# A change to a kernel

A Trainium2 kernel in raw Bass. Each change is traced through the code before it is run; then its result is given, and at the end why.

## The inputs

From the reference program:

~~~python
kernel_name = 'mk_conv_seq_d1_conv_nchw256_r4_8e952e'
~~~

The reference program's inputs, by name, type and shape:

~~~text
x: float32 [32, 64, 16, 16]
L0_conv_dw0_w: float32 [64, 1, 3, 3]
L0_conv_dw0_s: float32 [64]
L0_conv_dw0_b: float32 [64]
L0_conv_f0_w1: float32 [128, 64, 1, 1]
L0_conv_f0_s1: float32 [128]
L0_conv_f0_b1: float32 [128]
L0_conv_f0_w2: float32 [64, 128, 1, 1]
L0_conv_f0_s2: float32 [64]
L0_conv_f0_b2: float32 [64]
L0_conv_wq: float32 [64, 64]
L0_conv_wkv: float32 [128, 64]
L0_conv_pos: float32 [1, 49, 64]
L0_conv_scale_p: float32 [1, 1, 64]
L0_conv_dwc_w: float32 [16, 1, 5, 5]
L0_conv_dwc_b: float32 [16]
L0_conv_proj_w: float32 [64, 64]
L0_conv_proj_b: float32 [64]
L0_conv_dw1_w: float32 [64, 1, 3, 3]
L0_conv_dw1_s: float32 [64]
L0_conv_dw1_b: float32 [64]
L0_conv_f1_w1: float32 [128, 64, 1, 1]
L0_conv_f1_s1: float32 [128]
L0_conv_f1_b1: float32 [128]
L0_conv_f1_w2: float32 [64, 128, 1, 1]
L0_conv_f1_s2: float32 [64]
L0_conv_f1_b2: float32 [64]
~~~

## The kernel

This version passes the check below. Parts that the changes do not touch are left out, as marked.

~~~python
from contextlib import ExitStack
import numpy as np
import concourse.bass as bass
from concourse import mybir
F32 = mybir.dt.float32
BF16 = mybir.dt.bfloat16
ALU = mybir.AluOpType
ACT = mybir.ActivationFunctionType
AX_X = mybir.AxisListType.X
B, C, HW, HID = 32, 64, 16, 128
NH, HD, WR = 4, 16, 7
PX = HW * HW
NG = 8
GP = 2
GC = GP * PX
# ... lines 16 to 28 stand in the diff
def columns(table):
    at, out = 0, {}
# ... lines 31 to 36 left out
def shape_constants():
    c = np.zeros((128, CTOT), np.float32)
    def put(name):
# ... lines 40 to 45 stand in the diff
    n_band = tok // HW * WR + tok % HW - WR * wx
    pair, low = tok // 64, tok % 64
    bot_ok = low >= 32
    n_bot = (low // HW - 2) * WR + tok % HW - WR * wx
    same = wx[:, None] == wx[None]
# ... lines 51 to 68 left out
    for dy in range(5):
        for dx in range(5):
# ... lines 71 to 75 left out
    for y in range(WR):
        for dx in range(5):
            for x_out in range(HW):
                x_in = x_out + dx - 2
# ... lines 80 to 82 left out
class Count:
    def __init__(self, sem):
        self.sem, self.n = sem, 0
    def mark(self, ins):
        ins.then_inc(self.sem, 1)
# ... lines 88 to 101 stand in the diff
            return ctx.enter_context(nc.sbuf_tensor(name, list(shape), dt))
        def sem(name):
            return ctx.enter_context(nc.semaphore(name))
        ps = ctx.enter_context(nc.psum_tensor("ps", [128, 8 * 512], F32))
        def bank(k, n=1):
            return ps[:, 512 * k:512 * (k + n)]
        P_DW, P_H, P_QK, P_V = 0, 1, 3, 6
        cst = sb("cst", 128, CTOT)
        wts = sb("wts", 128, WTOT)
        def cc(name, p=128):
            a, b = CCOL[name]
            return cst[0:p, a:b]
        def ww(name, p=128):
# ... lines 115 to 128 stand in the diff
        wqk = sb("wqk_bd", 128, 4, C)
        wv = sb("wv_bd", 128, 2, C)
        projt = sb("projt", 128, 2, C)
        projc = sb("projc", 128, 1)
# ... lines 133 to 141 left out
        padr = sb("padr", 96, C)
# ... lines 143 to 153 left out
        vband = sb("vband", 128, NG, 8, C)
        vbot = sb("vbot", 128, NG, 2, C)
# ... lines 156 to 162 stand in the diff
        y = sb("y", 128, NG, GC)
        w1s = y[:, NG - 1, 0:256].rearrange("p (s n) -> p s n", s=2)
# ... lines 165 to 167 left out
        tbot = sb("tbot", 128, HD, 128)
        fmband = sb("fmband", TOK, NG * 8, C)
# ... lines 170 to 178 stand in the diff
        sq_ready, t3_ready, s6_ready = sem("sq_ready"), sem("t3_ready"), sem("s6_ready")
        ratio_ready, foc_ready, kf_ready = sem("ratio_ready"), sem("foc_ready"), sem("kf_ready")
        v_ready, vm_ready = sem("v_ready"), sem("vm_ready")
        kv_ps, kv_ready, ks_ps, prod_ready, q2_ready = sem("kv_ps"), sem("kv_ready"), sem("ks_ps"), sem("prod_ready"), sem("q2_ready")
        qt_ps, qt_ready, y_ps, y_ready = sem("qt_ps"), sem("qt_ready"), sem("y_ps"), sem("y_ready")
        fm_ps, fm_ready = sem("fm_ps"), sem("fm_ready")
        tp_ps, ysum_ready, pj_ps = sem("tp_ps"), sem("ysum_ready"), sem("pj_ps")
        stored = sem("stored")
# ... lines 187 to 240 stand in the diff
            eng.memset(projt[:, :, :], 0.0).then_inc(zeroed, 1)
            eng.memset(ones[:, :], 1.0).then_inc(zeroed, 1)
            eng.memset(tbot[:, :, :], 0.0).then_inc(zeroed, 1)
            eng.wait_ge(c_in, 16)
            def cubes(g):
                eng.wait_ge(sq_ready, g + 1)
                eng.wait_ge(tk_ready, g + 1)
                if g >= 2:
                    eng.wait_ge(q2_ready, g - 1)
                eng.tensor_tensor(t3[:, g % 2, :, :], sq[:, :, :], tqk[:, g % 2, :, :], ALU.mult).then_inc(t3_ready, 1)
            def halves2(g):
                if g >= 1:
                    eng.wait_ge(ratio_ready, g)
                eng.wait_ge(sq_ready, g + 1)
                halves = sq[:, :, :].rearrange("p t (s c) -> p (t s) c", c=C)
                eng.tensor_tensor(half2[:, :, :], halves[:, :, 0:C // 2], halves[:, :, C // 2:C], ALU.add).then_inc(half2_ready, 1)
            def halves6(g):
                eng.wait_ge(s6_ready, g + 1)
                halves = s6[:, :, :].rearrange("p t (s c) -> p (t s) c", c=C)
                eng.tensor_tensor(halves[:, :, 0:C // 2], halves[:, :, 0:C // 2], halves[:, :, C // 2:C], ALU.add).then_inc(half6_ready, 1)
            def mask_band(g):
# ... lines 262 to 268 left out
            def mask_bot(g):
                eng.wait_ge(v_ready, 2 * (g + 1))
                if g >= 1:
                    eng.wait_ge(kv_ps, g)
                for w in range(6):
# ... lines 274 to 336 stand in the diff
                    eng.wait_ge(h_ps, 2 * m + a + 1)
                    if m >= 2 and a == 0:
                        eng.wait_ge(f_ps, m - 1)
                    eng.activation(hid[:, m % 2, a, :], bank(P_H + a), ACT.Relu,
                                   bias=ww(f"f{s}b1")).then_inc(h_ready, 1)
            def take_v(g):
                eng.wait_ge(v_ps, g + 1)
                eng.activation(vband[:, g, :, :], ps[:, 512 * P_V:512 * P_V + 512].rearrange("p (s c) -> p s c", c=C),
                               ACT.Copy).then_inc(v_ready, 1)
                eng.activation(vbot[:, g, :, :], ps[:, 512 * P_V + 512:512 * P_V + 640].rearrange("p (s c) -> p s c", c=C),
                               ACT.Copy).then_inc(v_ready, 1)
            def squares(g):
                eng.wait_ge(tq_ready, g + 1)
                eng.wait_ge(tk_ready, g + 1)
                if g >= 1:
                    eng.wait_ge(ratio_ready, g)
                eng.activation(sq[:, :, :], tqk[:, g % 2, :, :], ACT.Square).then_inc(sq_ready, 1)
            def sixth(g):
                eng.wait_ge(t3_ready, g + 1)
                if g >= 1:
                    eng.wait_ge(ratio_ready, g)
                eng.activation(s6[:, :, :], t3[:, g % 2, :, :], ACT.Square).then_inc(s6_ready, 1)
            def ratio(g):
                eng.wait_ge(ratio_ready, g + 1)
                eng.activation(foc[:, g % 2, :], nrm[:, 3, :], ACT.Sqrt).then_inc(foc_ready, 1)
            def take_qt(g):
                eng.wait_ge(qt_ps, g + 1)
                eng.activation(qt[:, :, :], bank(P_V).rearrange("p (j n) -> p j n", j=GP), ACT.Copy).then_inc(qt_ready, 1)
            def take_kv(g):
# ... lines 366 to 368 left out
                src = ps[:, 512 * P_QK:512 * P_QK + 1536].rearrange("p (k n) -> p k n", k=3)[:, :, 0:384]
# ... lines 370 to 372 left out
                last.then_inc(kv_ready, 1)
            def take_y(g):
                eng.wait_ge(y_ps, g + 1)
                eng.activation(y[:, g, :], bank(P_V + 1), ACT.Copy).then_inc(y_ready, 1)
            def take_fm(c):
                eng.wait_ge(fm_ps, c + 1)
                half, part = chunk(c)
                if part < 4:
                    src = bank(FM_BANK[c])[0:TOK].rearrange("p (d s h) -> p s d h", d=4, h=NH)
                    dst = fmband[:, 32 * half:32 * half + 32, 16 * part:16 * part + 16]
                else:
                    src = bank(FM_BANK[c]).rearrange("p (d s h) -> p s d h", d=HD, h=NH)
                    dst = fmbot[:, 8 * half:8 * half + 8, :]
                eng.activation(dst.rearrange("p s (d h) -> p s d h", h=NH), src, ACT.Copy).then_inc(fm_ready, 1)
            def take_matrix(qs):
                for q in qs:
                    eng.wait_ge(matrix_ps, q + 1)
# ... lines 390 to 401 stand in the diff
                p = slice(64 * a, 64 * a + 64)
                for s in range(2):
                    eng.activation(w1t[p, s, a, :], bank(3)[p, 128 * s:128 * s + 128], ACT.Copy)
            eng.activation(w2t[:, :, :], bank(3)[:, 256:384].rearrange("p (s c) -> p s c", s=2), ACT.Copy)
            for a in range(2):
                p = slice(64 * a, 64 * a + 64)
                eng.activation(wv[p, a, :], bank(4)[p, 0:64], ACT.Copy)
                last = eng.activation(projt[p, a, :], bank(4)[p, 64:128], ACT.Copy)
            last.then_inc(blocks, 1)
# ... lines 411 to 418 stand in the diff
            eng.wait_ge(pos_ps, 1)
            for t in range(NT):
                k = t // 4
                last = eng.activation(pose[:, t, :], bank(5)[:, 256 + 64 * k:320 + 64 * k], ACT.Copy)
            last.then_inc(pos_read, 1)
# ... lines 424 to 492 stand in the diff
                s = m // NG
                for a in range(2):
                    eng.wait_ge(h_ready, 2 * m + a + 1)
                    last = eng.matmul(dw_bank(m)[64 * a:64 * a + 64], w2t[:, s, :], hid[:, m % 2, a, :], start=True, stop=True)
                last.then_inc(f_ps, 1)
            def by_token(g, o, w, n):
                for t in range(4):
                    at = PX * (t % 2) + TOK * (t // 2)
                    eng.matmul(ps[:, o + n * t:o + n * t + n], x2[:, g, at:at + 128], w, start=True, stop=True)
                for j in range(GP):
                    at = PX * j + PX - 64
# ... lines 504 to 506 left out
            def project_qk(g):
# ... lines 508 to 510 left out
                eng.wait_ge(res_ready, g + 1)
                if g >= 2:
                    eng.wait_ge(kv_ready, g - 1)
                by_token(g, 512 * P_QK, wqk[:, :, :].rearrange("p s c -> p (s c)"), 2 * TC).then_inc(qk_ps, 1)
            def pad_sums():
                eng.wait_ge(pads_focused, 1)
                eng.wait_ge(h_ready, 2)
                eng.matmul(bank(P_H)[0:96, 0:64], cc("pad_sum", 49), kpad[:, 5, :], start=True, stop=True).then_inc(pads_ps, 1)
            def project_v(g):
                if g == 0:
                    eng.wait_ge(band_matrix, 4)
                else:
                    eng.wait_ge(prod_ready, g)
                by_token(g, 512 * P_V, wv[:, :, :].rearrange("p s c -> p (s c)"), TC).then_inc(v_ps, 1)
# ... lines 525 to 565 left out
            def attend(g):
                eng.wait_ge(kv_ready, g + 1)
                eng.wait_ge(qt_ready, g + 1)
                for j in range(GP):
                    for wy in range(3):
                        for wx in range(3):
                            slot = (6 * j + 3 * wy + wx if wy < 2 else 12 + 3 * j + wx)
                            ry, rx = slice(WR * wy, min(WR * wy + WR, HW)), slice(WR * wx, min(WR * wx + WR, HW))
                            for a in range(2):
                                p = slice(64 * a, 64 * a + 64)
                                src = qt[p, j, :].rearrange("p (h w) -> p h w", w=HW)[:, ry, rx]
                                dst = ps[p, 512 * (P_V + 1) + PX * j:512 * (P_V + 1) + PX * j + PX]
                                dst = dst.rearrange("p (h w) -> p h w", w=HW)[:, ry, rx]
                                last = eng.matmul(dst, kv[p, slot, :], src, start=True, stop=True)
                last.then_inc(y_ps, 1)
            def window_conv(c):
# ... lines 582 to 589 stand in the diff
                if part < 4:
                    for d in range(4):
# ... lines 592 to 595 left out
                else:
                    for dc in range(HD):
                        last = eng.matmul(out_ps[:, 32 * dc:32 * dc + 32], tbot[:, dc, :],
                                          vbot[:, gs, :, NH * dc:NH * dc + NH].rearrange("p g s h -> p (g s) h"),
# ... lines 600 to 609 stand in the diff
                    b, j = divmod(t, 2)
                    s = 8 * g + 2 * t
                    last = eng.transpose(v[:, j, TOK * b:TOK * b + TOK],
                                         fmband[:, s:s + 2, :].rearrange("p s c -> p (s c)"), cc("ident", TOK)[:, 0:TOK])
# ... lines 614 to 625 stand in the diff
                eng.transpose(bank(3)[:, 128 * s:128 * s + 128], w1s[:, s, :], ident)
            for s in range(2):
# ... lines 628 to 630 left out
            eng.transpose(bank(4)[:, 64:128], ww("proj", 64), cc("ident", 64)[:, 0:64]).then_inc(vp_ps, 1)
# ... lines 632 to 636 left out
            eng.wait_ge(zeroed, 6)
            eng.transpose(bank(5)[:, 0:128], wqks[:, :], ident)
            eng.matmul(bank(5)[:, 128:192], ones[:, :], dinv[:, :], start=True, stop=True).then_inc(inv_ps, 1)
# ... lines 640 to 649 left out
            eng.wait_ge(blocks, 1)
# ... lines 651 to 657 left out
                last = eng.matmul(bank(5)[:, 256 + 64 * k:320 + 64 * k], cc("pos_sel", 49)[:, 128 * k:128 * k + 128],
                                  kpad[:, 0, :], start=True, stop=True)
# ... lines 660 to 674 stand in the diff
                if 0 <= g2:
                    turn_q(g2)
                ffn2(n)
                for k in FM_SLOTS.get(n, []):
# ... lines 679 to 759 stand in the diff
                eng.wait_ge(qk_ps, g + 1)
                if g >= 2:
                    eng.wait_ge(t3_ready, g - 1)
                src = ps[:, 512 * P_QK:512 * P_QK + 1280].rearrange("p (t n) -> p t n", t=NT)
# ... lines 764 to 766 left out
            def k_raw(g):
# ... lines 768 to 770 left out
                src = ps[:, 512 * P_QK:512 * P_QK + 1280].rearrange("p (t n) -> p t n", t=NT)
                eng.tensor_tensor(kraw[:, :, :].rearrange("p t (a c) -> p t a c", a=2),
                                  src[:, :, TC:2 * TC].rearrange("p t (a c) -> p t a c", a=2),
                                  pose[:, :, :].unsqueeze(2).broadcast_to([128, NT, 2, C]), ALU.add).then_inc(kraw_ready, 1)
            def k_t(g):
# ... lines 776 to 782 left out
            def norm2(g):
                eng.wait_ge(half2_ready, g + 1)
                step.mark(eng.tensor_reduce(nrm[:, 0, :], half2[:, :, :], AX_X, ALU.add))
            def norm6(g):
                eng.wait_ge(half6_ready, g + 1)
                link(eng.tensor_reduce(nrm[:, 1, :], s6[:, :, :].rearrange("p t (s c) -> p (t s) c", c=C)[:, :, 0:C // 2], AX_X, ALU.add))
                link(eng.reciprocal(nrm[:, 2, :], nrm[:, 1, :]))
                eng.tensor_tensor(nrm[:, 3, :], nrm[:, 0, :], nrm[:, 2, :], ALU.mult).then_inc(ratio_ready, 1)
# ... lines 791 to 793 left out
            def k_focus(g):
                eng.wait_ge(foc_ready, g + 1)
                if g >= 1:
                    eng.wait_ge(kv_ps, g)
                eng.tensor_tensor(kf[:, :, :].rearrange("p t (a c) -> p t a c", a=2),
                                  t3[:, g % 2, :, TC:2 * TC].rearrange("p t (a c) -> p t a c", a=2),
                                  ratio_of(g, 1, C), ALU.mult).then_inc(kf_ready, 1)
            def q_dot(g):
                eng.wait_ge(ks_ps, g + 1)
                o = 512 * P_V
                eng.tensor_tensor(q2[:, :, :], ps[:, o:o + 640].rearrange("p (t n) -> p t n", t=NT),
                                  t3[:, g % 2, :, 0:TC], ALU.mult).then_inc(prod_ready, 1)
            def q_scale(g):
# ... lines 807 to 816 left out
            def q_final(g):
                eng.wait_ge(dve_step, step.den)
# ... lines 819 to 824 left out
            def add_fm(g):
                eng.wait_ge(tp_ps, g + 1)
                eng.wait_ge(y_ready, g + 1)
                eng.tensor_tensor(y[:, g, :], y[:, g, :], turn_bank(g), ALU.add).then_inc(ysum_ready, 1)
# ... lines 829 to 848 stand in the diff
            last.then_inc(scaled, 1)
# ... lines 850 to 856 stand in the diff
            link(eng.reciprocal(sp[:, 5:6], sp[:, 5:6]))
# ... lines 858 to 861 left out
            link(eng.scalar_tensor_tensor(sp[:, 7:8], ww("scale"), 0.0, sp[:, 6:7], ALU.max, ALU.add))
# ... lines 863 to 870 stand in the diff
                eng.tensor_copy(wqk[p, a:a + 3:2, :], bank(5)[p, 0:128].rearrange("p (s c) -> p s c", s=2))
            link(eng.tensor_copy(bc[:, :], bank(5)[:, 128:192]))
            eng.tensor_tensor(kpad[:, 0, :], ww("pos", 49), bc[0:49, :], ALU.mult).then_inc(pos_ready, 1)
# ... lines 874 to 880 stand in the diff
            link(eng.tensor_reduce(kpn[:, 0:1], kpad[:, 3, :], AX_X, ALU.add))
# ... lines 882 to 884 left out
            link(eng.reciprocal(kpn[:, 1:2], kpn[:, 1:2]))
# ... lines 886 to 892 stand in the diff
            def copy_bottom_matrix():
                eng.wait_ge(band_matrix, 4)
                eng.tensor_copy(tbot[32:64, :, 32:64], tband[0:32, :, 0:32])
# ... lines 896 to 902 stand in the diff
                for rest in ((32, 64), (64,)):
                    for at in rest:
                        p = slice(at, at + 32)
                        link(eng.tensor_tensor(padr[p, :], padr[p, :], padrhs[p, 0, :], ALU.subtract))
                        link(eng.tensor_copy(padrhs[p, 0, :], padr[p, :]))
# ... lines 908 to 980 stand in the diff
    f = {k.replace("L0_conv_", ""): np.ascontiguousarray(v) for k, v in inputs.items()}
# ... lines 982 to 985 left out
    def put(name, value, times=1):
        a, b = WCOL[name]
        value = value.reshape(value.shape[0], -1)
        for k in range(times):
            n = value.shape[0]
            w[n * k:n * k + n, a:a + value.shape[1]] = value
        return w[:, a:b]
    def put_twice(name, value):
        a, b = WCOL[name]
        n = value.shape[1]
# ... lines 996 to 1003 stand in the diff
        put(f"f{s}b2", f[f"f{s}_b2"], 2)
# ... lines 1005 to 1022 left out
~~~

## The check

Each version is built for the chip and then run in the instruction-level simulator with its race detector on. The run must end, and the outputs must be finite and agree with the reference within bounds. A version can fail by a data race, a semaphore race, a deadlock, NaN or inf, wrong values, a read of memory that it has not written, or a refusal by the build. The simulator fills memory that was never written with NaN and refuses most reads of bytes that still belong to an earlier tile. The race detector takes semaphore waits and drains, with what follows from them, as order. Queue order serves between TensorE's matmuls and transposes, except in the row-tile case below; on another engine it does not order a compute instruction's write after an earlier compute instruction's read, whatever the distance. It also counts as data races, when nothing orders them, two engines on one PSUM bank and 32-partition quadrant, reads included; two matmuls from different row tiles of one tiling mode into one bank and quadrant; and two Pool instructions in which different Q7 cores both read or both write the same 16 partitions, the cores being counted from each operand's start partition. A wait on an engine's compute instruction covers its earlier compute instructions. Most reads of SBUF or PSUM bytes last written under another tensor's name are refused, padding included.

## Change 1, to the kernel above

~~~diff
--- before.py
+++ after.py
@@ -16,13 +16,13 @@
 TOK = WR * HW
 NT = 5
 TC = 2 * C
-PITCH = HW + 1
-PROWS = 2 * HW + 1
-PADDED = 3 + (PROWS + 2) * PITCH
+GAP = PX + HW
+RING = 3
+TILES = 4
 EPS = 1e-6
-CONSTS = [("ident", 128), ("mask_band", 128), ("mask_bot", 128), ("head_mask", NH),
+CONSTS = [("ident", 128), ("eye3", 32), ("mask_band", 128), ("mask_bot", 128), ("head_mask", NH),
           ("win_band", 3), ("win_bot", 6), ("pos_sel", 256), ("pad_sum", 96), ("pad_of", 256), ("s1", WR * 35)]
-WEIGHTS = [("dw0w", 9), ("dw0s", 1), ("dw0b", 1), ("dw1w", 9), ("dw1s", 1), ("dw1b", 1),
+WEIGHTS = [("dw0w", 6), ("dw0s", 2), ("dw0b", 1), ("dw1w", 6), ("dw1s", 2), ("dw1b", 1),
            ("f0b1", 1), ("f0s1", 1), ("f0b2", 1), ("f0s2", 1), ("f1b1", 1), ("f1s1", 1), ("f1b2", 1), ("f1s2", 1),
            ("scale", 1), ("dwcb", 1), ("projb", 1), ("dwcw", 16), ("pos", 64),
            ("w1_0", 128), ("w1_1", 128), ("w2_0", 128), ("w2_1", 128), ("wqk", 128), ("wv", 128), ("proj", 128)]
@@ -40,6 +40,7 @@
         a, b = CCOL[name]
         return c[:, a:b]
     put("ident")[:] = np.eye(128)
+    put("eye3")[0:96] = np.tile(np.eye(32), (3, 1))
     tok = np.arange(128)
     band_ok = tok < TOK
     wx = np.minimum(tok % HW // WR, 2)
@@ -88,14 +89,7 @@
         self.n += 1
         return self.n
 def window_block_kernel(nc, x, weights, consts, s2_in, out):
-    TAP_ORDER = [0, 2, 6, 8]
-    PE_TAPS = [TAP_ORDER[:k] for k in (2, 3, 1, 1, 1, 2, 1, 1, 3, 3, 1, 2, 3, 3, 3, 3)]
-    TAPS = [[t for t in range(9) if t not in PE_TAPS[m]] for m in range(2 * NG)]
-    POOLED = [3, 4, 10, 11]
-    def first_on_vector(m):
-        return 2 if m in POOLED else 1
-    MOST = [max(map(len, PE_TAPS[:NG])), max(map(len, PE_TAPS[NG:]))]
-    x_v = x.rearrange("(g j a) c h w -> g (a c) j (h w)", j=GP, a=2)
+    x_v = x.rearrange("(g i) (e c) h w -> g c (i e) (h w)", i=2 * GP, e=2)
     out_v = out.rearrange("(g j a) c h w -> g (a c) j (h w)", j=GP, a=2)
     with ExitStack() as ctx:
         def sb(name, *shape, dt=F32):
@@ -115,14 +109,13 @@
             a, b = WCOL[name]
             return wts[0:p, a:b]
         ident = cc("ident")
-        xin = sb("xin", 128, NG, GC)
-        xp = sb("xp", 128, 2, PADDED)
-        acc = sb("acc", 128, 2, PROWS * HW)
+        xr = sb("xr", 96, RING, 2 * TILES, GAP)
+        x3 = sb("x3", 128, 2, GP, GAP)
         x1 = sb("x1", 128, 2, GC)
         hid = sb("hid", 128, 2, 2, GC)
         x2 = sb("x2", 128, NG, GC)
-        dwf = sb("dwf", 128, 2, 9)
-        diag = sb("diag", 128, sum(MOST), 128)
+        dwr = sb("dwr", 96, 2, 2, 3)
+        dwst = sb("dwst", 96, 2, 2, 3, 32)
         w1t = sb("w1t", 128, 2, 2, 128)
         w2t = sb("w2t", 128, 2, C)
         wqks = sb("wqks", 128, 128)
@@ -156,7 +149,6 @@
         vmb = sb("vmb", 128, 3, 8, C)
         vmt = sb("vmt", 128, 6, 2, C)
         kv = sb("kv", 128, 18, C)
-        tapx = sb("tapx", 128, PROWS * HW)
         den = sb("den", 128, 5, 40)
         q2 = sb("q2", 128, NT, TC)
         qt = sb("qt", 128, GP, PX)
@@ -170,9 +162,9 @@
         fmbot = sb("fmbot", 128, NG * 2, C)
         s2 = fmband[0:35, 0:HW * TOK // C, :].rearrange("p s c -> p (s c)")
         w_in, c_in, s2_arrived = sem("w_in"), sem("c_in"), sem("s2_arrived")
-        x_in = [sem(f"x_in{g}") for g in range(NG)]
-        zeroed = sem("zeroed")
-        xp_ready, dw_ps, x1_ready = sem("xp_ready"), sem("dw_ps"), sem("x1_ready")
+        xr_in = [sem(f"xr_in{k}") for k in range(RING)]
+        zeroed, xr_zero = sem("zeroed"), sem("xr_zero")
+        x3_ready, dw_ps, x1_ready = sem("x3_ready"), sem("dw_ps"), sem("x1_ready")
         h_ps, h_ready, f_ps, res_ready = sem("h_ps"), sem("h_ready"), sem("f_ps"), sem("res_ready")
         qk_ps, v_ps, tq_ready, kraw_ready, tk_ready = sem("qk_ps"), sem("v_ps"), sem("tq_ready"), sem("kraw_ready"), sem("tk_ready")
         half2_ready, half6_ready = sem("half2_ready"), sem("half6_ready")
@@ -187,54 +179,77 @@
         exp_ready, ln_ready, pad_root, band_matrix = sem("exp_ready"), sem("ln_ready"), sem("pad_root"), sem("band_matrix")
         ffn_ps, vp_ps, spread_ps, projc_ps, inv_ps = sem("ffn_ps"), sem("vp_ps"), sem("spread_ps"), sem("projc_ps"), sem("inv_ps")
         pos_ps, pads_ps, matrix_ps = sem("pos_ps"), sem("pads_ps"), sem("matrix_ps")
-        acc_added, tap_product = sem("acc_added"), sem("tap_product")
-        folded, acc_started = sem("folded"), sem("acc_started")
         rows_ready, pos_read, projc_read = sem("rows_ready"), sem("pos_read"), sem("projc_read")
-        abs_ready, u_ready, scaled, diag_ready, blocks = sem("abs_ready"), sem("u_ready"), sem("scaled"), sem("diag_ready"), sem("blocks")
+        abs_ready, u_ready, scaled, taps_ready, blocks = sem("abs_ready"), sem("u_ready"), sem("scaled"), sem("taps_ready"), sem("blocks")
         inv_ready, pos_ready, e_ready = sem("inv_ready"), sem("pos_ready"), sem("e_ready")
         pad_ratio, pads_focused, set_up, bottom_matrix = sem("pad_ratio"), sem("pads_focused"), sem("set_up"), sem("bottom_matrix")
-        dve_step = sem("dve_step")
-        FM_SLOTS = {4: [0], 5: [1, 2], 6: [3, 4], 8: [5], 9: [6, 7], 10: [8, 9]}
+        dve_step, pads_taken = sem("dve_step"), sem("pads_taken")
+        FM_SLOTS = {4: [0, 1], 5: [2, 3, 4], 8: [5, 6], 9: [7, 8, 9]}
         MATRIX_BANK = [1, 2, 6, 7]
-        FM_BANK = [1, 1, 2, 1, 2, 1, 1, 2, 3, 4]
+        FM_BANK = [1, 2, 1, 2, 1, 1, 2, 1, 2, 1]
         FM_PARTS = [2, 0, 1, 3, 4, 0, 2, 3, 1, 4]
-        MIXED = NG + 2
         SLOTS = 2 * NG
+        LATE = NG + 2
+        LEAD = 2
+        DW_BANK = [0] * LATE + [7, 0, 5, 6, 7, 0]
         def chunk(c):
             return c // 5, FM_PARTS[c]
         def chunks_before(n):
             return sum(len(chunks) for slot, chunks in FM_SLOTS.items() if slot < n)
         def dw_bank(m):
-            return bank(7 if m >= MIXED and m % 2 == 0 else P_DW)
+            return bank(DW_BANK[m])
+        def bank_before(m):
+            return max((k for k in range(m) if DW_BANK[k] == DW_BANK[m]), default=-1)
         def turn_bank(g):
-            return bank(1 if g < 4 else 3 + g % 2)
+            return bank(1 if g < 4 else 3)
         def project_bank(g):
-            return bank(2 if g < 4 else 5 + g % 2)
+            return bank(2 if g < 4 else 4)
+        def loads(m):
+            return 16 * sum(3 if k < NG else 3 * TILES for k in range(m % RING, m + 1, RING))
         block = ctx.enter_context(nc.Block())
-        def padded(m):
-            v = xp[:, m % 2, 1 + PITCH:1 + PITCH + GP * (HW + 1) * PITCH]
-            return v.rearrange("p (j h w) -> p j h w", j=GP, w=PITCH)[:, :, 0:HW, 0:HW]
-        def tap_rows(m, tap):
-            dy, dx = tap // 3 - 1, tap % 3 - 1
-            at = 1 + (1 + dy) * PITCH + dx
-            return xp[:, m % 2, at:at + PROWS * PITCH].rearrange("p (r w) -> p r w", w=PITCH)[:, :, 0:HW]
-        def shifted(m, tap):
-            dy, dx = tap // 3 - 1, tap % 3 - 1
-            at = 1 + (1 + dy) * PITCH + dx
-            full = xp[:, m % 2, :]
-            return bass.AP(full.tensor, full.offset + at, [list(full.ap[0]), [(HW + 1) * PITCH, GP], [PITCH, HW], [1, HW]])
+        def taps_of(m, tile, dx):
+            v = xr[:, m % RING, :, 0:PX]
+            v = v.rearrange("p (j t) n -> p t j n", j=GP) if m < NG else v.rearrange("p (t j) n -> p t j n", j=GP)
+            v = v[:, tile].rearrange("p j (h w) -> p j h w", w=HW)
+            return v[:, :, :, max(dx, 0):HW + min(dx, 0)]
         @block.sync
         def _(eng):
             eng.dma_start(wts[:, :], weights).then_inc(w_in, 16)
+            def load(m):
+                if m == 0:
+                    eng.wait_ge(xr_zero, 2)
+                if m >= RING:
+                    eng.wait_ge(dw_ps, m - RING + 1)
+                at = xr[:, m % RING, :, :]
+                eng.dma_start(at[32:64, :, 0:PX], x_v[m]).then_inc(xr_in[m % RING], 16)
+                eng.dma_start(at[0:32, :, HW:PX], x_v[m][:, :, 0:PX - HW]).then_inc(xr_in[m % RING], 16)
+                eng.dma_start(at[64:96, :, 0:PX - HW], x_v[m][:, :, HW:PX]).then_inc(xr_in[m % RING], 16)
+            def spread(m):
+                g = m - NG
+                eng.wait_ge(x3_ready, g + 1)
+                eng.wait_ge(dw_ps, m - RING + 1)
+                at = xr[:, m % RING, :, :].rearrange("p (t j) n -> p t (j n)", j=GP)
+                n = GP * GAP
+                for tile in range(TILES):
+                    src = x3[32 * tile:32 * tile + 32, g % 2, :, :].rearrange("p j n -> p (j n)")
+                    eng.dma_start(at[32:64, tile, 0:n], src).then_inc(xr_in[m % RING], 16)
+                    eng.dma_start(at[0:32, tile, HW:n], src[:, 0:n - HW]).then_inc(xr_in[m % RING], 16)
+                    eng.dma_start(at[64:96, tile, 0:n - HW], src[:, HW:n]).then_inc(xr_in[m % RING], 16)
+            def store(g):
+                eng.wait_ge(res_ready, NG + g + 1)
+                eng.dma_start(out_v[g], y[:, g, :].rearrange("p (j n) -> p j n", j=GP)).then_inc(stored, 16)
+            for m in range(NG):
+                load(m)
             for g in range(NG):
-                eng.dma_start(xin[:, g, :].rearrange("p (j n) -> p j n", j=GP), x_v[g]).then_inc(x_in[g], 16)
-            for g in range(NG):
-                eng.wait_ge(res_ready, NG + g + 1)
-                eng.dma_start(out_v[g], xin[:, g, :].rearrange("p (j n) -> p j n", j=GP)).then_inc(stored, 16)
+                spread(NG + g)
+                if g >= LEAD:
+                    store(g - LEAD)
+            for g in range(NG - LEAD, NG):
+                store(g)
             eng.wait_ge(stored, 16 * NG)
         @block.gpsimd
         def _(eng):
-            eng.memset(xp[:, :, :], 0.0).then_inc(zeroed, 1)
+            eng.memset(x3[:, :, :, PX:GAP], 0.0).then_inc(zeroed, 1)
             eng.memset(w1t[:, :, :, :], 0.0).then_inc(zeroed, 1)
             eng.memset(wqk[:, :, :], 0.0).then_inc(zeroed, 1)
             eng.memset(wv[:, :, :], 0.0).then_inc(zeroed, 1)
@@ -274,63 +289,22 @@
                     last = eng.tensor_scalar(vmt[:, w, :, :], vbot[:, g, :, :], cc("win_bot")[:, w:w + 1], 0.0,
                                              ALU.mult, ALU.add)
                 last.then_inc(vm_ready, 1)
-            def add_tap(m):
-                eng.wait_ge(acc_started, m + 1)
-                eng.wait_ge(tap_product, POOLED.index(m) + 1)
-                eng.tensor_tensor(acc[:, m % 2, :], acc[:, m % 2, :], tapx[:, :], ALU.add).then_inc(acc_added, 1)
-            for n in range(1, NG - 1):
-                g1 = n - 1
-                cubes(g1)
-                halves2(g1)
-                if n + 1 in POOLED:
-                    add_tap(n + 1)
-                halves6(g1)
-                mask_bot(g1)
-                mask_band(g1)
-            for n in range(NG - 1, NG + 2):
-                g1 = n - 1
-                if g1 < NG:
-                    halves2(g1)
-                    cubes(g1)
-                    mask_band(g1)
-                    mask_bot(g1)
-                if n + 1 in POOLED:
-                    add_tap(n + 1)
-                if g1 < NG:
-                    halves6(g1)
-            for n in range(NG + 2, SLOTS):
-                if n + 1 in POOLED:
-                    add_tap(n + 1)
+            for g in range(NG):
+                cubes(g)
+                halves2(g)
+                halves6(g)
+                mask_bot(g)
+                mask_band(g)
         @block.scalar
         def _(eng):
             eng.dma_start(cst[:, :], consts).then_inc(c_in, 16)
             eng.dma_start(s2[:, :], s2_in).then_inc(s2_arrived, 16)
-            def pad(g):
-                eng.wait_ge(x_in[g], 16)
-                if g == 0:
-                    eng.wait_ge(zeroed, 1)
-                if g >= 2:
-                    eng.wait_ge(x1_ready, g - 1)
-                    eng.wait_ge(dw_ps, g - 1)
-                eng.activation(padded(g), xin[:, g, :].rearrange("p (j h w) -> p j h w", j=GP, h=HW),
-                               ACT.Copy).then_inc(xp_ready, 1)
-            def start_acc(m):
+            def widened(m):
                 s = m // NG
-                eng.wait_ge(xp_ready, m + 1)
-                if m % NG == 0:
-                    eng.wait_ge(folded, s + 1)
+                eng.wait_ge(dw_ps, m + 1)
                 if m >= 2:
-                    eng.wait_ge(x1_ready, m - 1)
-                k = TAPS[m][0]
-                eng.activation(acc[:, m % 2, :].rearrange("p (r w) -> p r w", w=HW), tap_rows(m, k), ACT.Identity,
-                               bias=ww(f"dw{s}b"), scale=dwf[:, s, k:k + 1]).then_inc(acc_started, 1)
-                if m in POOLED:
-                    at = POOLED.index(m)
-                    if at >= 1:
-                        eng.wait_ge(acc_added, at)
-                    k = TAPS[m][1]
-                    eng.activation(tapx[:, :].rearrange("p (r w) -> p r w", w=HW), tap_rows(m, k), ACT.Copy,
-                                   scale=dwf[:, s, k:k + 1]).then_inc(tap_product, 1)
+                    eng.wait_ge(res_ready, m - 1)
+                eng.activation(x1[:, m % 2, :], dw_bank(m), ACT.Identity, bias=ww(f"dw{s}b")).then_inc(x1_ready, 1)
             def hidden(m):
                 s = m // NG
                 for a in range(2):
@@ -390,12 +364,11 @@
                     src = bank(MATRIX_BANK[q])[0:TOK, 0:448].rearrange("p (x y d) -> p d y x", x=4, y=WR)
                     dst = tband[:, :, :].rearrange("p d (y x) -> p d y x", x=HW)[:, :, :, 4 * q:4 * q + 4]
                     eng.activation(dst, src, ACT.Copy).then_inc(band_matrix, 1)
-            pad(0)
-            start_acc(0)
             eng.wait_ge(abs_ready, 1)
             eng.activation(sp[:, 1:2], sp[:, 0:1], ACT.Exp, scale=-1.0).then_inc(exp_ready, 1)
             eng.wait_ge(u_ready, 1)
             eng.activation(sp[:, 3:4], sp[:, 2:3], ACT.Ln).then_inc(ln_ready, 1)
+            widened(0)
             eng.wait_ge(zeroed, 5)
             eng.wait_ge(vp_ps, 1)
             for a in range(2):
@@ -411,8 +384,6 @@
             eng.wait_ge(spread_ps, 1)
             eng.activation(rrow[:, :, :], bank(7)[0:35, 0:WR * HD].rearrange("p (y d) -> p y d", d=HD),
                            ACT.Copy).then_inc(rows_ready, 1)
-            pad(1)
-            start_acc(1)
             take_matrix((0, 1))
             hidden(0)
             take_matrix((2,))
@@ -424,69 +395,57 @@
             eng.wait_ge(pad_ratio, 1)
             eng.activation(kpn[:, 2:3], kpn[:, 3:4], ACT.Sqrt).then_inc(pad_root, 1)
             take_matrix((3,))
-            for n in range(1, NG - 1):
+            for n in range(1, LATE):
                 g1, g2 = n - 1, n - 2
-                squares(g1)
-                take_v(g1)
-                pad(n + 1)
-                start_acc(n + 1)
+                if g1 < NG:
+                    squares(g1)
+                widened(n)
+                if g1 < NG:
+                    take_v(g1)
                 if 0 <= g2:
                     take_kv(g2)
                 hidden(n)
                 if 0 <= g2:
                     take_qt(g2)
-                sixth(g1)
-                for k in FM_SLOTS.get(n, []):
-                    take_fm(k)
-                ratio(g1)
-                if 0 <= g2:
-                    take_y(g2)
-            for n in range(NG - 1, NG + 2):
-                g1, g2 = n - 1, n - 2
-                if g1 < NG:
-                    squares(g1)
-                    take_v(g1)
-                take_kv(g2)
-                start_acc(n + 1)
-                hidden(n)
-                take_qt(g2)
                 if g1 < NG:
                     sixth(g1)
                 for k in FM_SLOTS.get(n, []):
                     take_fm(k)
-                take_y(g2)
                 if g1 < NG:
                     ratio(g1)
-            for n in range(NG + 2, SLOTS):
-                if n < SLOTS - 1:
-                    start_acc(n + 1)
-                for k in FM_SLOTS.get(n, []):
-                    take_fm(k)
+                if 0 <= g2:
+                    take_y(g2)
+            widened(LATE)
+            for n in range(LATE, SLOTS):
+                if n + 1 < SLOTS:
+                    widened(n + 1)
                 hidden(n)
         @block.tensor
         def _(eng):
             def conv(m):
-                s, g = divmod(m, NG)
-                eng.wait_ge(xp_ready, m + 1)
-                if m == next(k for k in range(MIXED, MIXED + 2) if k % 2 == 0):
+                s = m // NG
+                eng.wait_ge(xr_in[m % RING], loads(m))
+                if DW_BANK[m] == 7 and bank_before(m) < 0:
                     eng.wait_ge(y_ready, NG)
-                elif m > MIXED:
-                    eng.wait_ge(res_ready, m - 1)
-                elif m >= 1:
-                    eng.wait_ge(res_ready, m)
-                taps = PE_TAPS[m]
-                for i, tap in enumerate(taps):
-                    last = eng.matmul(dw_bank(m), diag[:, MOST[0] * s + i, :], shifted(m, tap), start=(i == 0), stop=(i == len(taps) - 1))
+                elif bank_before(m) >= 0:
+                    eng.wait_ge(res_ready, bank_before(m) + 1)
+                for dx in (0, -1, 1):
+                    for tile in range(TILES):
+                        dst = dw_bank(m)[32 * tile:32 * tile + 32].rearrange("p (r w) -> p r w", w=HW)
+                        last = eng.matmul(dst[:, :, max(-dx, 0):HW - max(dx, 0)], dwst[:, s, tile % 2, dx + 1, :],
+                                          taps_of(m, tile, dx), start=(dx == 0), stop=(dx == 1))
                 last.then_inc(dw_ps, 1)
             def ffn1(m):
                 s = m // NG
                 eng.wait_ge(x1_ready, m + 1)
                 if m >= 1:
                     eng.wait_ge(h_ready, 2 * m)
+                if m == 1:
+                    eng.wait_ge(pads_taken, 1)
                 if m > min(FM_SLOTS):
                     eng.wait_ge(fm_ready, chunks_before(m))
-                if NG <= m + 1 < NG + 4:
-                    eng.wait_ge(xp_ready, m + 2)
+                if 0 <= m + LEAD - NG < 4:
+                    eng.wait_ge(x3_ready, m + LEAD - NG + 1)
                 for a in range(2):
                     eng.matmul(bank(P_H + a), w1t[:, s, a, :], x1[:, m % 2, :], start=True, stop=True).then_inc(h_ps, 1)
             def ffn2(m):
@@ -582,8 +541,9 @@
                 half, part = chunk(c)
                 if c == 0:
                     eng.wait_ge(bottom_matrix, 1)
-                if FM_BANK[c] >= 3:
-                    eng.wait_ge(kv_ready, NG)
+                same = [k for k in range(c) if FM_BANK[k] == FM_BANK[c]]
+                if same:
+                    eng.wait_ge(fm_ready, same[-1] + 1)
                 eng.wait_ge(v_ready, 8 * (half + 1))
                 gs = slice(4 * half, 4 * half + 4)
                 out_ps = bank(FM_BANK[c])
@@ -600,10 +560,10 @@
                                           start=True, stop=True)
                 last.then_inc(fm_ps, 1)
             def turn_fm(g):
-                eng.wait_ge(fm_ready, chunks_before(g + NG - 1))
-                eng.wait_ge(h_ready, 2 * (g + NG - 1))
-                if g >= 6:
-                    eng.wait_ge(ysum_ready, g - 1)
+                eng.wait_ge(fm_ready, chunks_before(g + NG - LEAD))
+                eng.wait_ge(h_ready, 2 * (g + NG - LEAD))
+                if g >= 1:
+                    eng.wait_ge(ysum_ready, g)
                 v = turn_bank(g).rearrange("p (j n) -> p j n", j=GP)
                 eng.transpose(v[:, :, PX - 64:PX], fmbot[:, 2 * g:2 * g + 2, :].rearrange("p s c -> p (s c)"), ident)
                 for t in range(4):
@@ -614,12 +574,12 @@
                 last.then_inc(tp_ps, 1)
             def project(g):
                 eng.wait_ge(ysum_ready, g + 1)
-                if g >= 6:
-                    eng.wait_ge(xp_ready, NG + g - 1)
+                if g >= 1:
+                    eng.wait_ge(x3_ready, g)
                 eng.matmul(project_bank(g), projt[:, :, :].rearrange("p a c -> p (a c)"), y[:, g, :],
                            start=True, stop=True).then_inc(pj_ps, 1)
             eng.wait_ge(c_in, 16)
-            eng.wait_ge(diag_ready, 1)
+            eng.wait_ge(taps_ready, 1)
             conv(0)
             eng.wait_ge(scaled, 1)
             for s in range(2):
@@ -660,15 +620,21 @@
             last.then_inc(pos_ps, 1)
             ffn2(0)
             matrix(3)
-            for n in range(1, NG - 1):
-                g1, g2 = n - 1, n - 2
-                project_qk(g1)
+            for n in range(1, LATE):
+                g1, g2, c = n - 1, n - 2, n + LEAD - NG
+                if g1 < NG:
+                    project_qk(g1)
                 if n == 1:
                     pad_sums()
+                if 0 <= c:
+                    turn_fm(c)
                 if 0 <= g2:
                     key_sum(g2)
                 conv(n)
-                project_v(g1)
+                if g1 < NG:
+                    project_v(g1)
+                if 0 <= c:
+                    project(c)
                 if 0 <= g2:
                     key_value(g2)
                 ffn1(n)
@@ -679,81 +645,35 @@
                     window_conv(k)
                 if 0 <= g2:
                     attend(g2)
-            for n in range(NG - 1, NG + 2):
-                g1, g2, c = n - 1, n - 2, n + 1 - NG
-                if g1 < NG:
-                    project_qk(g1)
-                turn_fm(c)
-                conv(n)
-                key_sum(g2)
-                if g1 < NG:
-                    project_v(g1)
-                project(c)
-                key_value(g2)
-                turn_q(g2)
-                ffn1(n)
-                ffn2(n)
-                for k in FM_SLOTS.get(n, []):
-                    window_conv(k)
-                attend(g2)
-            for n in range(NG + 2, SLOTS):
-                c = n + 1 - NG
+            conv(LATE)
+            for n in range(LATE, SLOTS):
+                c = n + LEAD - NG
                 if c < NG:
                     turn_fm(c)
-                conv(n)
+                if n + 1 < SLOTS:
+                    conv(n + 1)
+                ffn1(n)
                 if c < NG:
                     project(c)
-                for k in FM_SLOTS.get(n, []):
-                    window_conv(k)
-                ffn1(n)
                 ffn2(n)
         @block.vector
         def _(eng):
             step = Count(dve_step)
             def link(ins):
                 eng.wait_ge(dve_step, step.mark(ins))
-            def fold(s):
-                link(eng.tensor_scalar(dwf[:, s, :], ww(f"dw{s}w"), ww(f"dw{s}s"), None, ALU.mult))
-                eng.tensor_scalar(dwf[:, s, 4:5], dwf[:, s, 4:5], 1.0, None, ALU.add).then_inc(folded, 1)
-                eng.wait_ge(folded, s + 1)
-            def diagonals(s):
-                for i, tap in enumerate(TAP_ORDER[:MOST[s]]):
-                    last = eng.tensor_scalar(diag[:, MOST[0] * s + i, :], ident, dwf[:, s, tap:tap + 1], None, ALU.mult)
-                return last
-            def tap(m, i):
-                s = m // NG
-                k = TAPS[m][i]
-                a = acc[:, m % 2, :].rearrange("p (r w) -> p r w", w=HW)
-                w = dwf[:, s, k:k + 1]
-                if i == first_on_vector(m):
-                    if m in POOLED:
-                        eng.wait_ge(acc_added, POOLED.index(m) + 1)
-                    else:
-                        eng.wait_ge(acc_started, m + 1)
-                else:
-                    eng.wait_ge(dve_step, step.last)
-                step.mark(eng.scalar_tensor_tensor(a, tap_rows(m, k), w, a, ALU.mult, ALU.add))
-                step.last = step.n
-            done = [first_on_vector(m) for m in range(SLOTS)]
-            def taps(m, count):
-                if m < SLOTS:
-                    for i in range(done[m], min(done[m] + count, len(TAPS[m]))):
-                        tap(m, i)
-                        done[m] += 1
-            def combine(m):
-                eng.wait_ge(dw_ps, m + 1)
-                eng.wait_ge(dve_step, step.last)
-                if m >= 2:
-                    eng.wait_ge(h_ps, 2 * (m - 1))
-                full = acc[:, m % 2, :]
-                a = bass.AP(full.tensor, full.offset, [list(full.ap[0]), [(HW + 1) * HW, GP], [1, PX]])
-                eng.tensor_tensor(x1[:, m % 2, :].rearrange("p (j n) -> p j n", j=GP),
-                                  dw_bank(m).rearrange("p (j n) -> p j n", j=GP), a, ALU.add).then_inc(x1_ready, 1)
+            def spread_taps(s):
+                link(eng.tensor_tensor(dwr[:, s, :, :], ww(f"dw{s}w", 96).rearrange("p (e x) -> p e x", e=2),
+                                       ww(f"dw{s}s", 96).unsqueeze(2).broadcast_to([96, 2, 3]), ALU.mult))
+                link(eng.tensor_scalar(dwr[32:64, s, :, 1], dwr[32:64, s, :, 1], 1.0, None, ALU.add))
+                return eng.tensor_tensor(dwst[:, s, :, :, :].rearrange("p e x c -> p (e x) c"),
+                                         cc("eye3", 96).unsqueeze(1).broadcast_to([96, 6, 32]),
+                                         dwr[:, s, :, :].rearrange("p e x -> p (e x)").unsqueeze(2).broadcast_to([96, 6, 32]),
+                                         ALU.mult)
             def residual(m):
                 s, g = divmod(m, NG)
                 eng.wait_ge(f_ps, m + 1)
                 eng.wait_ge(x1_ready, m + 1)
-                dst = x2[:, g, :] if s == 0 else xin[:, g, :]
+                dst = x2[:, g, :] if s == 0 else y[:, g, :]
                 eng.scalar_tensor_tensor(dst, dw_bank(m), ww(f"f{s}b2"), x1[:, m % 2, :], ALU.add, ALU.add)\
                    .then_inc(res_ready, 1)
             def q_t(g):
@@ -829,20 +749,20 @@
             def attended(g):
                 m = NG + g
                 eng.wait_ge(pj_ps, g + 1)
-                eng.wait_ge(dw_ps, m - 1)
-                eng.wait_ge(x1_ready, m - 1)
-                for j in range(GP):
-                    last = eng.scalar_tensor_tensor(padded(m)[:, j], project_bank(g)[:, PX * j:PX * j + PX]
-                                                    .rearrange("p (h w) -> p h w", w=HW), projc[:, 0:1],
-                                                    x2[:, g, PX * j:PX * j + PX].rearrange("p (h w) -> p h w", w=HW),
-                                                    ALU.add, ALU.add)
-                last.then_inc(xp_ready, 1)
+                if g == 0:
+                    eng.wait_ge(zeroed, 1)
+                else:
+                    eng.wait_ge(xr_in[(m - 2) % RING], loads(m - 2))
+                eng.scalar_tensor_tensor(x3[:, g % 2, :, 0:PX], project_bank(g).rearrange("p (j n) -> p j n", j=GP),
+                                         projc[:, 0:1], x2[:, g, :].rearrange("p (j n) -> p j n", j=GP),
+                                         ALU.add, ALU.add).then_inc(x3_ready, 1)
+            eng.memset(xr[0:32, :, :, 0:HW], 0.0).then_inc(xr_zero, 1)
+            eng.memset(xr[64:96, :, :, PX - HW:PX], 0.0).then_inc(xr_zero, 1)
             eng.wait_ge(w_in, 16)
             link(eng.tensor_scalar(sp[:, 4:5], ww("scale"), -1.0, None, ALU.mult))
             eng.tensor_tensor(sp[:, 0:1], ww("scale"), sp[:, 4:5], ALU.max).then_inc(abs_ready, 1)
-            fold(0)
             eng.wait_ge(c_in, 16)
-            diagonals(0).then_inc(diag_ready, 1)
+            spread_taps(0).then_inc(taps_ready, 1)
             for s in range(2):
                 eng.tensor_scalar(w1s[:, s, :], ww(f"w1_{s}"), ww(f"f{s}s1"), None, ALU.mult)
                 last = eng.tensor_scalar(w2s[:, s, :], ww(f"w2_{s}", 64), ww(f"f{s}s2", 64), None, ALU.mult)
@@ -850,7 +770,6 @@
             eng.wait_ge(exp_ready, 1)
             eng.tensor_scalar(sp[:, 2:3], sp[:, 1:2], 1.0, None, ALU.add).then_inc(u_ready, 1)
             eng.wait_ge(u_ready, 1)
-            taps(0, 2)
             link(eng.tensor_scalar(sp[:, 5:6], sp[:, 2:3], 1.0, None, ALU.subtract))
             link(eng.tensor_scalar(sp[:, 6:7], sp[:, 5:6], 0.0, None, ALU.is_equal))
             link(eng.tensor_tensor(sp[:, 5:6], sp[:, 5:6], sp[:, 6:7], ALU.add))
@@ -863,8 +782,6 @@
             link(eng.reciprocal(inv[:, :], sp[:, 7:8]))
             eng.tensor_scalar(wqks[:, :], ww("wqk"), inv[:, 0:1], None, ALU.mult)
             eng.tensor_scalar(dinv[:, :], cc("ident", 64)[:, 0:64], inv[0:64, 0:1], None, ALU.mult).then_inc(inv_ready, 1)
-            taps(0, 9)
-            combine(0)
             eng.wait_ge(inv_ps, 1)
             for a in range(2):
                 p = slice(64 * a, 64 * a + 64)
@@ -874,7 +791,6 @@
             for a in range(2):
                 last = eng.tensor_scalar(etile[:, a, :], bc[:, :], EPS, None, ALU.mult)
             last.then_inc(e_ready, 1)
-            taps(1, 1)
             link(eng.tensor_scalar(kpad[:, 1, :], ww("pos", 49), 0.0, EPS, ALU.max, ALU.add))
             link(eng.tensor_tensor(kpad[:, 2, :], kpad[:, 1, :], bc[0:49, :], ALU.mult))
             link(eng.tensor_tensor(kpad[:, 3, :], kpad[:, 2, :], kpad[:, 2, :], ALU.mult))
@@ -886,7 +802,6 @@
             eng.tensor_tensor(kpn[:, 3:4], kpn[:, 0:1], kpn[:, 1:2], ALU.mult).then_inc(pad_ratio, 1)
             eng.wait_ge(projc_ps, 1)
             eng.tensor_tensor(projc[:, :], bank(3)[:, 0:1], ww("projb"), ALU.add).then_inc(projc_read, 1)
-            taps(1, 3)
             residual(0)
             eng.wait_ge(pad_root, 1)
             eng.tensor_scalar(kpad[:, 5, :], kpad[:, 4, :], kpn[:, 2:3], None, ALU.mult).then_inc(pads_focused, 1)
@@ -896,7 +811,8 @@
                 eng.tensor_copy(tbot[96:128, :, 96:128], tband[0:32, :, 0:32]).then_inc(bottom_matrix, 1)
             def take_pad_sums():
                 eng.wait_ge(pads_ps, 1)
-                link(eng.tensor_copy(padr[:, :], bank(P_H)[0:96, 0:64]))
+                eng.tensor_copy(padr[:, :], bank(P_H)[0:96, 0:64]).then_inc(pads_taken, 1)
+                eng.wait_ge(pads_taken, 1)
             def pads():
                 eng.tensor_copy(pad_of[:, :, :], cc("pad_of", 96).rearrange("p (k n) -> p k n", k=2))
                 link(eng.tensor_copy(padrhs[:, 0, :], padr[:, :]))
@@ -908,73 +824,34 @@
                 for s in range(1, 8):
                     last = eng.tensor_copy(padrhs[:, s, :], padrhs[:, 0, :])
                 last.then_inc(set_up, 1)
-            for n in range(1, NG - 1):
-                g1, g2 = n - 1, n - 2
-                k_raw(g1)
-                q_t(g1)
-                k_t(g1)
-                if 0 <= g2:
+            for n in range(1, SLOTS):
+                g1, g2, c = n - 1, n - 2, n + LEAD - NG
+                if g1 < NG:
+                    k_raw(g1)
+                    q_t(g1)
+                    k_t(g1)
+                if 0 <= c < NG:
+                    add_fm(c)
+                if 0 <= g2 < NG:
                     q_dot(g2)
                 if n == 2:
                     copy_bottom_matrix()
-                taps(n, 9)
                 if n == 1:
                     take_pad_sums()
-                combine(n)
-                if n == 1:
                     pads()
                 if n == 3:
-                    fold(1)
-                    diagonals(1)
-                if 0 <= g2:
+                    spread_taps(1).then_inc(taps_ready, 1)
+                if 0 <= g2 < NG:
                     q_scale(g2)
                     q_final(g2)
-                residual(n)
-                taps(n + 1, 1)
-                norm2(g1)
-                taps(n + 1, 2)
-                norm6(g1)
-                taps(n + 1, 1)
-                k_focus(g1)
-            for n in range(NG - 1, NG + 2):
-                g1, g2, c = n - 1, n - 2, n + 1 - NG
-                if g1 < NG:
-                    q_t(g1)
-                    k_raw(g1)
-                    k_t(g1)
-                taps(n, 1)
-                add_fm(c)
-                q_dot(g2)
-                q_scale(g2)
-                taps(n, 1)
-                attended(c)
-                q_final(g2)
-                taps(n, 9)
-                combine(n)
+                if 0 <= c < NG:
+                    attended(c)
                 if g1 < NG:
                     norm2(g1)
-                taps(n + 1, 3)
                 residual(n)
                 if g1 < NG:
                     norm6(g1)
-                taps(n + 1, 1)
-                if g1 < NG:
                     k_focus(g1)
-            for n in range(NG + 2, SLOTS):
-                c = n + 1 - NG
-                if n > MIXED:
-                    residual(n - 1)
-                if c < NG:
-                    add_fm(c)
-                taps(n, 9)
-                combine(n)
-                if c < NG:
-                    attended(c)
-                taps(n + 1, 1)
-                taps(n + 1, 1)
-                taps(n + 1, 1)
-                taps(n + 1, 1)
-            residual(SLOTS - 1)
 def kernel(**inputs):
     import concourse.bacc as bacc
     from concourse.bass_utils import run_bass_kernel_spmd
@@ -996,8 +873,8 @@
         w[0:value.shape[0], a:a + n] = value
         w[0:value.shape[0], a + n:b] = value
     for s in range(2):
-        put(f"dw{s}w", f[f"dw{s}_w"].reshape(C, 9), 2)
-        put(f"dw{s}s", f[f"dw{s}_s"], 2)
+        put(f"dw{s}w", f[f"dw{s}_w"].reshape(2, 32, 3, 3).transpose(2, 1, 0, 3).reshape(96, 6))
+        put(f"dw{s}s", np.ascontiguousarray(f[f"dw{s}_s"].reshape(2, 32).T), 3)
         put(f"dw{s}b", f[f"dw{s}_b"], 2)
         put(f"f{s}b1", f[f"f{s}_b1"])
         put(f"f{s}s1", f[f"f{s}_s1"])
~~~

### Trace

1. The diff, hunk by hunk.
 - Constants: adds `eye3`; `dw*w` 9→6 columns, `dw*s` 1→2.
 - `x_v`: 32-channel slices over 8 (image, half) slots.
 - Buffers: removes `xin, xp, acc, dwf, diag, tapx`; adds `xr` [96,3,8,272], `x3` [128,2,2,272], `dwr`, `dwst`.
 - Semaphores: `xr_in[3]`, `xr_zero`, `x3_ready`, `taps_ready`, `pads_taken`.
 - PSUM tables: `DW_BANK`, `FM_BANK`, `FM_SLOTS`, turn and project banks.
 - Sync: `load`, `spread`, `store`. Pool: one loop, no `add_tap`. Scalar: `widened`. Tensor: 12 matmuls per `conv`. Vector: `spread_taps`, output into `y`, new loop.
 - Host: packing of taps and scales.

2. Does the tap geometry hold? `(i e)` with image i=2j+a gives slot 4j+(2a+e), so `(j t)` with t=2a+e lands on partitions 64a+32e+c, the old `(a c)` layout. For m≥8 `(t j)` matches `spread`. Partitions 0:32 hold x[n-16], 32:64 x[n], and 64:96 x[n+16]. The host transpose (2,1,0,3) puts dy on partition 32·dy+c and columns (e,dx). For dx=1 the input columns are 1:16 and output 0:15; for dx=-1, 0:15 and 1:16. These agree. The +1 sits on `dwr[32:64, s, :, 1]`, the centre. `eye3` makes each K=96, M=32 stationary operand three diagonals.

3. Are the borders zero? Phase 1: the Vector memsets clear rows 0:16 of partitions 0:32 and 240:256 of 64:96 in all slots; `load` leaves them alone and waits for `xr_zero` 2. Phase 2: for j=1 the top row comes from src 256:272, the gap of j=0; the j=0 bottom row comes from the same gap; the j=1 bottom ends at 528=272+256, from gap src 528:544. Pool zeroed the gaps; `attended(0)` waits for `zeroed` 1 and the DMA waits for `x3_ready`. The j=0 top row stays zero, since `spread` starts at HW. Every byte read is written.

4. Does the accumulation survive? dx=0 has start=True and covers all 16 columns of its 32-partition quadrant. The Trainium skill's PSUM page states that `first_mm` clears only bank × written quadrants, so the four tiles do not disturb each other; dx=±1 then add. All start at row 0 with K=96, so no two row tiles meet. Output starts 0/32/64/96 are legal.

5. Are the DMA counts exact? `loads(0)`=48, `loads(7)`=144 (k=1,4,7), `loads(8)`=48+48+192=288, `loads(15)`=720. `load(m)` and `spread(m)` first wait for `dw_ps` m-2, i.e. `conv(m-3)`, which waited for the slot's full earlier count. So no later increment can help an earlier wait, and slot reuse is ordered. `x3` slot reuse at g≥2 waits for `loads(m-2)`, all twelve DMAs; at g=1 the wait is harmless.

6. Is x1 safe? `widened(m)` waits for `res_ready` m-1, thus `residual(m-2)`, itself behind `ffn2(m-2)` and `ffn1(m-2)`. `ffn2(m)` overwrites the conv bank after `h_ready`, which follows `x1_ready`. The bias in `wts` is covered: ScalarE waited for `abs_ready`, raised after `w_in`. `dwst` for s=1 has no direct wait in `conv(8)`, yet `spread_taps(1)` at n=3 precedes `attended(0)` at n=6 on VectorE, and that leads through `x3_ready` and the DMA to `conv(8)`.

7. Banks, early. n=1: `pad_sums` uses bank 1 and `ffn1(1)` waits for `pads_taken`. n=6: `turn_fm(0)` needs h_ready 12 and fm_ready 5 before bank 1; `project(0)` takes bank 2 behind the same waits; `ffn1(6)` needs x3_ready 1, after both reads. Slots 5 and 9 reuse banks 1 and 2 between chunks through `fm_ready` same[-1]+1. `ffn1(5)` waits for fm_ready 2 and `turn_fm(4)` for 10. Chunks 5 and 6 need v_ready 16, given by `take_v(7)` at n=8, ahead of `take_fm`.

8. Banks, late. `conv(10)` on bank 7 waits for y_ready 8. `conv(12)` and `conv(13)` on banks 5 and 6 have no wait of their own. Can a reader remain? `take_kv(7)` and `take_qt(7)` precede `take_y(7)` on ScalarE, so y_ready 8 covers them; `attend(7)` also waited for kv_ready 8 and qt_ready 8. `conv(11)` waits for res_ready 10, beyond `q_dot(7)` on VectorE. `conv(14)` waits for res 11, `conv(15)` for res 12. `turn_fm(4)` on bank 3 and `project(4)` on bank 4 follow `attend(7)` in the PE queue.

9. Any cycle at n=6? PE: turn_fm(0), key_sum(4), conv(6), project_v(5), project(0), key_value(4), ffn1(6). VectorE: add_fm(0), q_dot(4), scale and final, attended(0), norm2, residual(6), norm6. `project(0)` needs only ysum 1, `attended(0)` needs pj 1, `ffn1(6)` needs x3_ready 1, `norm6` needs `sixth(5)`, after hidden(6). All advance. At n=10: conv(11) needs `spread(11)`, from attended(3) at n=9, and res 10; sync's `store(0)` before it needs res 9. At n=14: conv(15) needs attended(7) from n=13. The chain ends.

10. Output in `y[g]`: `residual(8+g)` follows `attended(g)`, which waited for pj_ps g+1, so project's read is over; `store(g)` waits for res_ready 9+g. `w1s` in y[7] was consumed in the setup.

11. Operands: `spread_taps` inputs start in quadrant 0, with `link` waits between dependent steps; the 32-partition memset at 64 is aligned. ScalarE and VectorE never read one bank together late: widened(11) uses bank 0 while residual(10) uses 7.

12. Space. Added: 26112+4352+48+1536+128=32176 bytes. Removed: 16384+4784+4224+3072+2112+72=30648, and 16 from `wts`. Growth is 1512 bytes per partition. The printed tensors plus sizes implied by use of the hidden ones come near 208 KiB (212992), but the hidden declarations, any aliases among them and the scratch setting are left out, so the total cannot be closed. This is the main open risk.

13. Weighing: no race, count error, deadlock or wrong index survives. The riskiest new access is the rewrite of `xr` slots by twelve DMAs, closed by `eng.wait_ge(dw_ps, m - RING + 1)` and `loads(m)`. The forecast is a pass, with lack of space as the leading alternative.

Verdict before the run: it passes the check (chance of passing: 66 in 100).

### Result

The version passed the check. It also gave the right result on a Trainium2 chip.

## Why change 1 passed

A near version failed with a data race:

~~~text
RaceCondition: Single-core race (core 0)
WRITE(x1) without proper synchronization with prior op READ(x1) which is DVE instruction #202, but this WRITE is only synchronized with DVE instructions through #201.
Prior Instruction I-2427 : DVE TensorScalarPtr wait:S[x1_ready]>=11 out=[dt.float32@y_set+1024:[[4096, 128], [1, 512]]] in=[dt.float32@ps_set+3584:[[4096, 128], [1, 512]], dt.float32@wts_set+24:[[1005, 128], [1, 1]], dt.float32@x1_set:[[1024, 128], [1, 512]]] op0=AluOpType.add reverse0=False op1=AluOpType.add reverse1=False apply_transpose=False is_tensor_scalar_addr=False is_scalar_tensor_tensor=True is_tensor_tensor_scan=False negate_second_output=False  update:S[res_ready]++1
[cut]
~~~

From that version to this one:

~~~diff
--- before.py
+++ after.py
@@ -304,5 +304,5 @@
                 eng.wait_ge(dw_ps, m + 1)
                 if m >= 2:
-                    eng.wait_ge(h_ps, 2 * (m - 1))
+                    eng.wait_ge(res_ready, m - 1)
                 eng.activation(x1[:, m % 2, :], dw_bank(m), ACT.Identity, bias=ww(f"dw{s}b")).then_inc(x1_ready, 1)
             def hidden(m):
~~~

Each `x1` slot has two readers: `ffn1(m)` on TensorE and `residual(m)` on VectorE. After the change ScalarE's `widened` rewrites the slot, so its wait must cover both. `eng.wait_ge(res_ready, m - 1)` means `residual(m-2)` has finished. That op waited for `f_ps` m-1, whose `ffn2(m-2)` follows `ffn1(m-2)` on TensorE.

The near version waited for `h_ps` 2(m-1), which covers only `ffn1(m-2)`. Its message shows a VectorE read with `x1_ready` >= 11, bank 7 (offset 3584) and `y` offset 1024: `residual(10)`. The unnamed writer is likely `widened(12)`.

Up to m=11 the conv chain hid the gap: `conv(11)` reuses bank 0 and waits for `res_ready` 10, and `conv(10)` follows `conv(9)`, which waited for 9. `conv(12)` takes bank 5 with `bank_before` = -1, so it has no `res_ready` wait, and of the residuals only those through `residual(9)` are proven. The message agrees: synchronized only through #201, while the read is #202.

The kernel before the change used the same `h_ps` wait in `combine`, but on VectorE beside `residual`; its `dve_step` wait on taps issued after `residual(m-2)` covered that read. The deciding rule, that a cross-engine rewrite needs a wait covering every reader, comes from the check's text and the message.

The trace in hindsight. The forecast was right. Step 6 decided it: `res_ready` m-1 was followed to `residual(m-2)` and through `ffn2(m-2)` to `ffn1(m-2)`, so both `x1` readers were closed. Step 8 noted that `conv(12)` and `conv(13)` have no wait of their own, but only asked about readers of their banks; it did not connect this with `x1`, where it makes this line essential, and step 13 ranked the `xr` rewrite as riskiest.

Step 11 is false in "`spread_taps` inputs start in quadrant 0": the centre add reads and writes `dwr[32:64, ...]`, quadrant 1. It has one SBUF tensor input, so nothing breaks.

Step 12's growth of 1512 bytes recounts correctly; its near-208 KiB total rested on left-out declarations and a guess, and the pass settles that the kernel fits.

To carry over. When a buffer's writer moves to another engine, list every reader of the slot and check that the writer's wait covers each one. Test this especially at the iterations where rotating PSUM banks removes a wait that had covered a reader indirectly.
